# A change to a kernel

A Trainium2 kernel in raw Bass. Each change is traced through the code before it is run; then its result is given, and at the end why.

## The inputs

From the reference program:

~~~python
kernel_name = 'mk_audio_tower_d2_tok_aud1d768_r4_79a2a0'
~~~

The reference program's inputs, by name, type and shape:

~~~text
x: float32 [32, 40000]
L0_tok_mel_filters: float32 [40, 51]
L0_tok_dct: float32 [13, 40]
L0_tok_w_proj: float32 [13, 192]
L0_tok_b_proj: float32 [192]
L0_attn_w_qkv: float32 [576, 192]
L0_attn_b_qkv: float32 [576]
L0_attn_w_proj: float32 [192, 192]
L0_attn_b_proj: float32 [192]
L0_ffn_ln1_g: float32 [192]
L0_ffn_ln1_b: float32 [192]
L0_ffn_qkv_w: float32 [192, 576]
L0_ffn_proj_w: float32 [192, 192]
L0_ffn_proj_b: float32 [192]
L0_ffn_ln2_g: float32 [192]
L0_ffn_ln2_b: float32 [192]
L0_ffn_gate_w: float32 [192, 8]
L0_ffn_gate_b: float32 [8]
L0_ffn_w1: float32 [8, 192, 768]
L0_ffn_b1: float32 [8, 768]
L0_ffn_w2: float32 [8, 768, 192]
L0_ffn_b2: float32 [8, 192]
L1_attn_w_key: float32 [512, 192]
L1_attn_w_value: float32 [512, 192]
L1_attn_w_query: float32 [512, 192]
L1_attn_w_gate: float32 [8, 192]
L1_attn_w_out: float32 [192, 512]
L1_ffn_switch_w: float32 [192, 8]
L1_ffn_switch_b: float32 [8]
L1_ffn_w1: float32 [8, 192, 768]
L1_ffn_b1: float32 [8, 768]
L1_ffn_w2: float32 [8, 768, 192]
L1_ffn_b2: float32 [8, 192]
~~~

## The kernel

This version passes the check below. Parts that the changes do not touch are left out, as marked.

~~~python
# ... lines 1 to 4 stand in the diff
F32 = mybir.dt.float32
BF16 = mybir.dt.bfloat16
I32 = mybir.dt.int32
I16 = mybir.dt.int16
ALU = mybir.AluOpType
ACT = mybir.ActivationFunctionType
AX = mybir.AxisListType
RMAX = bass.bass_isa.ReduceOp.max
B, AUDIO, HOP, FRAME = 32, 40000, 160, 100
S = 1 + (AUDIO - FRAME) // HOP
TR = S // 2
N = B * S
NT = N // TR
BINS = FRAME // 2 + 1
FILTERS, MFCC = 40, 13
D = 192
DH = D // 2
HEADS, HD = 12, 16
GROUPS = HEADS // 4
HPB = 32
PAIRS = HEADS // 2
QK = 2 * GROUPS * 128
QKV = QK + D
# ... lines 28 to 37 left out
BIG = 3.0e38
BITS = 28
MEM_HEADS, MEM = 8, 512
DECAY = 0.95
PARTS_Q, PARTS_K = (0, 0, 0, 1, 1, 2), (0, 1, 2, 0, 1, 0)
STACK = len(PARTS_Q) * HD
# ... lines 44 to 57 left out
    def sb(self, name, shape, dt=F32):
        return self.ctx.enter_context(self.nc.sbuf_tensor(self.prefix + name, shape, dt))
    def ps(self, name, shape, dt=F32):
        return self.ctx.enter_context(self.nc.psum_tensor(self.prefix + name, shape, dt))
    def sem(self, name):
        self.sems.append(self.ctx.enter_context(self.nc.semaphore(self.prefix + name)))
        return self.sems[-1]
class Chain:
    def __init__(self, eng, sem):
        self.eng, self.sem, self.n, self.base = eng, sem, 0, 0
    def start(self, base):
        self.base, self.n = base, 0
    def of(self, ins):
        self.n += 1
        ins.then_inc(self.sem, 1)
        return ins
    def sync(self):
        self.eng.wait_ge(self.sem, self.base + self.n)
    def link(self, ins):
        self.of(ins)
        self.sync()
class Row:
    def __init__(self, b, u, k, first=False):
        self.b, self.u, self.k, self.first = b, u, k, first
def rows(eng, body):
    with eng.Fori(0, B // 2) as i:
        for u in range(2):
            body(Row(i * 2 + u, u, i))
def rows_skewed(eng, first, step, last):
    first(Row(0, 0, 0))
    with eng.Fori(0, B // 2 - 1) as i:
        step(Row(i * 2 + 1, 1, i), Row(i * 2, 0, i))
        step(Row(i * 2 + 2, 0, i + 1), Row(i * 2 + 1, 1, i))
    end = Row(B - 1, 1, B // 2 - 1)
    step(end, Row(B - 2, 0, B // 2 - 1))
    last(end)
def load_store_rows(sp, load, store):
    load(Row(0, 0, 0, first=True))
    load(Row(1, 1, 0, first=True))
# ... lines 97 to 102 left out
def rows_deep(eng, step, depth, n=B):
# ... lines 104 to 122 left out
        self.passed = c.sem(name + "ln_passed")
        self.rstd_ready = c.sem(name + "rstd_ready")
def inverse_root(nc, pool, ln, n):
    pool.wait_ge(ln.ve_ready, n + 1)
    nc.gpsimd.tensor_tensor(ln.rstd[0:TR, :], ln.ve[0:TR, :], ln.half[0:TR, :], ALU.pow).then_inc(ln.rstd_ready, 1)
# ... lines 128 to 136 left out
def norm_apply(nc, dve, src, dst, ln, n):
    dve.wait_ge(ln.rstd_ready, n + 1)
    for t in range(2):
        last = nc.vector.tensor_scalar(dst[0:TR, t, :], src[0:TR, t, :], ln.mv[0:TR, t, 0:1], ln.rstd[0:TR, t:t + 1],
                                       ALU.subtract, ALU.mult)
    return last
# ... lines 143 to 146 left out
def par(keep, name, p=128):
    i = PAR[name]
    return keep["par"][0:p, i:i + 1]
class Scalars:
    def __init__(self, nc, ch, tile, first):
        self.nc, self.ch, self.tile, self.at = nc, ch, tile, first
# ... lines 153 to 180 left out
    both = [s.tt(s.tt(e[:, 0:1], e[:, 1:2], ALU.max), e[:, 2:3], ALU.max) for e in (top, low)]
    s1 = s.scale(*both)
    inv1 = s.inverse(s1, out=col("inv1"))
    zero1 = s.round(s.tt(both[1], inv1, ALU.mult))
    most1 = s.ts(zero1, -1.0, ALU.mult, 255.0, ALU.add)
    s.ts(most1, MAGIC, ALU.add, out=col("top1"))
# ... lines 187 to 190 left out
    s.ts(inv2, s1, ALU.mult, out=cols("ratio_q"))
# ... lines 192 to 199 left out
    s.tt(unit, inv, ALU.mult, out=col("c_a"))
# ... lines 201 to 213 left out
    s.tt(c_int, s.tt(b_half, b_half, ALU.mult), ALU.subtract, out=col("c_rest"))
# ... lines 215 to 217 left out
    scale = s.ts(s.scale(extrema[:, 0:1], extrema[:, 1:2]), 1.0, ALU.mult, out=col(name + "_scale"))
# ... lines 219 to 230 left out
        last = nc.tensor.matmul(ps[0:TR, t, 0:width], xT[:, 1, t * TR:t * TR + TR], w[:, 1, 0:width],
                                start=False, stop=True)
    return last
def project_heads(nc, ps, w, xT, slot, m):
    nc.tensor.matmul(ps[:, slot, 0:S], w[0:DH, 0, m * 128:m * 128 + 128], xT[0:DH, 0, :], start=True, stop=False)
    return nc.tensor.matmul(ps[:, slot, 0:S], w[0:DH + 1, 1, m * 128:m * 128 + 128], xT[:, 1, :], start=False, stop=True)
def project_values(nc, ps, w, xT):
    for t in range(2):
        nc.tensor.matmul(ps[0:TR, t, 0:D], xT[0:DH, 0, t * TR:t * TR + TR], w[0:DH, 0, QK:QKV], start=True, stop=False)
        last = nc.tensor.matmul(ps[0:TR, t, 0:D], xT[:, 1, t * TR:t * TR + TR], w[0:DH + 1, 1, QK:QKV],
                                start=False, stop=True)
    return last
def setup_pass(nc, io, keep):
    with ExitStack() as stack:
        c = Ctx(nc, stack, "setup_")
        amax = c.sb("amax", [128, 2, QKV])
        scale = c.sb("scale", [128, QKV])
# ... lines 248 to 255 left out
        names = ["ident", "padmask", "falling", "tile_start"]
# ... lines 257 to 261 left out
        def _(sp):
            for n in names:
                sp.dma_start(keep[n][:], io[n]).then_inc(loaded, 16)
            sp.dma_start(keep["wqkv"][:], io["wqkv"]).then_inc(loaded, 16)
# ... lines 266 to 283 left out
        def _(dve):
# ... lines 285 to 298 left out
            for h in range(2):
                ch.link(nc.vector.tensor_tensor(keep["wqkv"][0:DH, h, :], q[0:DH, h, :], scale[0:DH, :], ALU.mult))
# ... lines 301 to 303 left out
            ch.link(nc.vector.tensor_copy(keep["identb"][:], keep["ident"][:]))
            ch.link(nc.vector.tensor_copy(keep["tri"][:], tri[:]))
def token_pass(nc, io, keep):
    with ExitStack() as stack:
# ... lines 308 to 315 left out
        dct = c.sb("dct", [FILTERS, MFCC])
        wtok = c.sb("wtok", [MFCC + 1, D])
# ... lines 318 to 327 stand in the diff
        ps_h = c.ps("ps_h", [128, 2, 256])
        ps_xT = c.ps("ps_xT", [128, 2, 256])
        ps_qk = c.ps("ps_qk", [128, 6, 256])
        ps_v = c.ps("ps_v", [128, 2, 256])
# ... lines 332 to 343 left out
        passed = c.sem("passed")
        h1_done = c.sem("h1_done")
        h1_stored = [c.sem(f"h1_stored{u}") for u in range(2)]
        xn_ready = c.sem("xn_ready")
# ... lines 348 to 356 stand in the diff
        scalars = c.sem("scalars")
        n_wload = 4
        block = stack.enter_context(nc.Block())
        @block.sync
        def _(sp):
# ... lines 362 to 365 left out
            def load(r):
                b, u = r.b, r.u
                if not r.first:
                    sp.wait_ge(frT_ps, b - 1)
                    sp.sem_inc(passed, 1)
                src = io["x"][b].rearrange("(t p s) -> p t s", t=2, p=TR)[:, :, 0:FRAME]
                sp.dma_start(frames[0:TR, u, :, :], src).then_inc(frames_in[u], 16)
            def store(r):
                b, u = r.b, r.u
                sp.wait_ge(h1_done, b + 2)
                sp.dma_start(io["h1"][b], h1[0:TR, u, :, :]).then_inc(h1_stored[u], 16)
                sp.wait_ge(xnT_ready, b + 1)
                sp.dma_start(io["xnT"][b], xnT[0:DH, u, :, :]).then_inc(xnT_stored[u], 16)
            load_store_rows(sp, load, store)
            for u in range(2):
                sp.wait_ge(h1_stored[u], 16 + 8 * B)
                sp.wait_ge(xnT_stored[u], 16 + 8 * B)
        @block.tensor
        def _(pe):
            pe.wait_ge(loaded, 16 * n_wload)
            pe.wait_ge(inited, 3)
            def front(r):
# ... lines 388 to 404 left out
                def project():
                    pe.wait_ge(mfcc_ready, b + 1)
                    pe.wait_ge(h1_done, b + 1)
                    for t in range(2):
                        last = nc.tensor.matmul(ps_h[0:TR, t, 0:D], mfcc[:, t * TR:t * TR + TR], wtok[:], start=True, stop=True)
                    last.then_inc(h_ps, 1)
                return [transposes, spectrum, filters, cepstrum, project]
            def back(r):
                b, u = r.b, r.u
                def transposes():
                    pe.wait_ge(xn_ready, b + 1)
# ... lines 416 to 439 stand in the diff
                act.sem_inc(xnT_stored[u], 16)
            act.wait_ge(inited, 3)
            def front(r):
# ... lines 443 to 448 left out
                nc.scalar.activation(logmel[:], ps_mel[0:FILTERS, 0, 0:S], ACT.Ln, bias=tiny[0:FILTERS, :]).then_inc(log_ready, 1)
                act.wait_ge(mfcc_ps, b + 1)
                nc.scalar.activation(mfcc[0:MFCC, :], ps_mel[0:MFCC, 1, 0:S], ACT.Copy).then_inc(mfcc_ready, 1)
            def back(r):
                b, u = r.b, r.u
# ... lines 454 to 463 stand in the diff
            nc.gpsimd.memset(mfcc[:], 1.0).then_inc(inited, 1)
            pool.wait_ge(ln.half_ready, 1)
            def body(r):
                b, u = r.b, r.u
# ... lines 468 to 529 stand in the diff
    with ExitStack() as stack:
        c = Ctx(nc, stack, "quant_")
        xnT = c.sb("xnT", [DH + 1, 2, 2, S])
        x1 = c.sb("x1", [128, 6, S])
        v1 = c.sb("v1", [128, 2, D])
        i1 = c.sb("i1", [128, 6, S], BF16)
        j1 = c.sb("j1", [128, 2, D], BF16)
        x2 = c.sb("x2", [128, 6, S])
        v2 = c.sb("v2", [128, 2, D])
        qk = c.sb("qk", [128, 2, 6, S], BF16)
        v = c.sb("v", [128, 2, 2, D], BF16)
        row_max = c.sb("row_max", [128, 2, 2 * HEADS])
        least = c.sb("least", [128, PAIRS])
        ext = c.sb("ext", [128, 2])
        acc = c.sb("acc", [128, 2])
        extrema = c.sb("extrema", [128, 2])
        ps_qk = c.ps("ps_qk", [128, 6, 256])
        ps_v = c.ps("ps_v", [128, 2, 256])
        ps_s = c.ps("ps_s", [128, 2, 2, 2, 256])
        passed = c.sem("passed")
# ... lines 550 to 555 stand in the diff
        i1_ready = c.sem("i1_ready")
        x2_ready = c.sem("x2_ready")
        qk_ready = c.sem("qk_ready")
        v_ready = c.sem("v_ready")
        scores_ps = c.sem("scores_ps")
        pair_done = c.sem("pair_done")
        row_max_ready = c.sem("row_max_ready")
        chain = c.sem("chain")
        acc_ready = c.sem("acc_ready")
        all_ready = c.sem("all_ready")
        scalars = c.sem("scalars")
# ... lines 567 to 597 stand in the diff
                pe.wait_ge(pair_done, r.b * PAIRS + (p + 1))
                for e in range(2):
                    g, at = (2 * p + e) // 4, HPB * ((2 * p + e) % 4)
                    for t in range(2):
# ... lines 602 to 633 stand in the diff
            pool.wait_ge(acc_ready, 1)
            nc.gpsimd.partition_all_reduce(extrema[:], acc[:], 128, RMAX).then_inc(all_ready, 1)
        @block.vector
        def _(dve):
            ch = Chain(dve, chain)
            ch.of(nc.vector.memset(acc[:, 0:1], -BIG))
            ch.of(nc.vector.memset(acc[:, 1:2], BIG))
            ch.sync()
            def first_quantiser(r):
                dve.wait_ge(x1_done, r.b + 2)
                nc.vector.tensor_scalar(i1[:], x1[:], par(keep, "top1"), MAGIC, ALU.min, ALU.subtract)
                dve.wait_ge(v1_done, r.b + 2)
                nc.vector.tensor_scalar(j1[0:TR], v1[0:TR], par(keep, "top1", TR), MAGIC, ALU.min, ALU.subtract)\
# ... lines 647 to 659 stand in the diff
                nc.vector.tensor_reduce(least[0:TR, p:p + 1], s_, AX.XYZ, ALU.min).then_inc(pair_done, 1)
            def row_end(r):
                ch.sync()
                dve.wait_ge(pair_done, r.b * PAIRS + (PAIRS + 2))
                nc.vector.tensor_reduce(ext[0:TR, 0:1], row_max[0:TR, r.u, :], AX.X, ALU.max).then_inc(row_max_ready, 1)
                ch.of(nc.vector.tensor_reduce(ext[0:TR, 1:2], least[0:TR, :], AX.X, ALU.min))
                ch.sync()
                dve.wait_ge(row_max_ready, r.b + 1)
                ch.of(nc.vector.tensor_tensor(acc[0:TR, 0:1], acc[0:TR, 0:1], ext[0:TR, 0:1], ALU.max))
# ... lines 669 to 694 stand in the diff
def lagged(r, before, p, lag):
    if p >= lag:
        return r, p - lag
    return (before, PAIRS + p - lag) if before is not None else None
def integer_softmax_pass(nc, io, keep):
    with ExitStack() as stack:
        c = Ctx(nc, stack, "isoft_")
        unit = [128, 2, 2, 2, S]
        qk = c.sb("qk", [128, 2, 6, S], BF16)
        v = c.sb("v", [128, 2, 2, D], BF16)
        vf = c.sb("vf", [128, 2, 2, HEADS, HD + 1])
        maxima = c.sb("maxima", [128, B, 2 * HEADS])
        rounded = c.sb("rounded", [128, B, 2 * HEADS])
        steps = c.sb("steps", [128, B, 2 * HEADS], BF16)
# ... lines 709 to 721 left out
        ext = c.sb("ext", [128, 2])
        acc = c.sb("acc", [128, 2])
        extrema = c.sb("extrema", [128, 2])
# ... lines 725 to 734 left out
        v_ready = c.sem("v_ready")
        mcol_ready = c.sem("mcol_ready")
        passed = c.sem("passed")
# ... lines 738 to 752 left out
        stored = [c.sem(f"stored{u}") for u in range(2)]
        chain = c.sem("chain")
        acc_ready = c.sem("acc_ready")
        all_ready = c.sem("all_ready")
# ... lines 757 to 759 left out
        def _(sp):
            sp.dma_start(maxima[0:TR], io["row_max"].rearrange("b p h -> p b h")).then_inc(maxima_in, 16)
            def load(r):
                if not r.first:
                    sp.wait_ge(scores_ps, r.b * PAIRS - PAIRS)
                    sp.sem_inc(passed, 1)
                    sp.wait_ge(v_ready, r.b - 1)
                    sp.sem_inc(passed, 1)
                sp.dma_start(qk[:, r.u], io["qk"][r.b]).then_inc(rows_in[r.u], 16)
                sp.dma_start(v[0:TR, r.u], io["v"][r.b]).then_inc(rows_in[r.u], 16)
            def store(r):
                sp.wait_ge(o_ready, r.b + 1)
                sp.dma_start(io["o"][r.b], o[0:TR, r.u]).then_inc(stored[r.u], 16)
            load_store_rows(sp, load, store)
            for u in range(2):
                sp.wait_ge(stored[u], 16 + 8 * B)
        @block.tensor
        def _(pe):
            pe.sem_inc(unit_pv, 2)
            pe.sem_inc(pv_done, 2)
            def scores(r, p):
# ... lines 781 to 783 left out
                pe.wait_ge(d0_done, r.b * PAIRS + (p + 1))
# ... lines 785 to 790 left out
                for e in range(2):
                    g, at = (2 * p + e) // 4, HPB * ((2 * p + e) % 4)
                    for i in range(2):
                        last = nc.tensor.matmul(ps_s[0:TR, p % 2, e, i, 0:S],
                                                qk[at:at + HPB, r.u, GROUPS + g, i * TR:i * TR + TR],
                                                qk[at:at + HPB, r.u, g, :], start=True, stop=True)
                last.then_inc(scores_ps, 1)
            def values(r, p):
                if p == 0:
                    pe.wait_ge(v_ready, r.b + 1)
                    pe.wait_ge(o_read, r.b + 1)
                pe.wait_ge(e_done, r.b * PAIRS + (p + 3))
# ... lines 803 to 811 left out
                if p == PAIRS - 1:
                    pe.wait_ge(unit_pv, r.b * PAIRS + (PAIRS + 2))
                    pe.sem_inc(pv_done, 1)
# ... lines 815 to 824 stand in the diff
            act.sem_inc(e_done, 2)
            act.sem_inc(o_read, 2)
# ... lines 827 to 829 left out
            nc.scalar.activation(rounded[0:TR], maxima[0:TR], ACT.Identity, scale=par(keep, "c_a", TR),
                                 bias=keep["magic"][0:TR, :]).then_inc(rounded_ready, 1)
            def quantise(r, p):
                n = r.b * PAIRS + (p + 1)
                act.wait_ge(scores_ps, n)
                nc.scalar.activation(t[0:TR, p % 2], ps_s[0:TR, p % 2, :, :, 0:S], ACT.Identity,
                                     scale=par(keep, "c_a", TR), bias=keep["magic"][0:TR, :]).then_inc(t_ready, 1)
            def round_k(r, p):
                act.wait_ge(kf_ready, r.b * PAIRS + (p + 1))
                nc.scalar.activation(k[0:TR, p % 2], kf[0:TR, p % 2], ACT.Identity,
                                     bias=keep["magic"][0:TR, :]).then_inc(k_ready, 1)
            def square(r, p):
                act.wait_ge(rem_ready, r.b * PAIRS + (p + 1))
                nc.scalar.activation(sq[0:TR, p % 2], rem[0:TR, p % 2], ACT.Square,
                                     bias=par(keep, "b_half", TR)).then_inc(sq_ready, 1)
            def step(r, before):
                for p in range(PAIRS):
                    quantise(r, p)
                    for f, lag in ((round_k, 1), (square, 2)):
                        at = lagged(r, before, p, lag)
                        if at:
                            f(*at)
            def last(r):
                round_k(r, PAIRS - 1)
                square(r, PAIRS - 2)
                square(r, PAIRS - 1)
            rows_skewed(act, lambda r: step(r, None), step, last)
        @block.gpsimd
        def _(pool):
# ... lines 859 to 861 left out
            def prepare(r):
# ... lines 863 to 868 left out
                last.then_inc(v_ready, 1)
            def divide(r, p):
                pool.wait_ge(d_ready, r.b * PAIRS + (p + 1))
# ... lines 872 to 874 left out
            def power(r, p):
                pool.wait_ge(k_ready, r.b * PAIRS + (p + 1))
# ... lines 877 to 887 left out
            def first(r):
                prepare(r)
                work(r, None, range(mid))
            def step(r, before):
                prepare(r)
                work(before, None, range(mid, PAIRS))
                work(r, before, range(mid))
            def last(r):
                work(r, None, range(mid, PAIRS))
                power(r, PAIRS - 1)
# ... lines 898 to 967 left out
            def last(r):
                remainder(r, PAIRS - 1)
                exponential(r, PAIRS - 2)
                exponential(r, PAIRS - 1)
                ch.start(r.b * per_row + ahead)
                normalise(r)
# ... lines 974 to 984 left out
        scale = c.sb("scale", [128, D])
        bias = c.sb("bias", [128, D])
        scaled = c.sb("scaled", [128, 2, 2, D])
        y = c.sb("y", [128, 2, 2, D])
        ext = c.sb("ext", [128, 2])
        acc = c.sb("acc", [128, 2])
        extrema = c.sb("extrema", [128, 2])
# ... lines 992 to 994 left out
        passed = c.sem("passed")
# ... lines 996 to 1003 left out
        stored = [c.sem(f"stored{u}") for u in range(2)]
        chain = c.sem("chain")
        acc_ready = c.sem("acc_ready")
        all_ready = c.sem("all_ready")
# ... lines 1008 to 1012 left out
            def load(r):
                if not r.first:
                    sp.wait_ge(x_ready, r.b - 1)
                    sp.sem_inc(passed, 1)
                sp.dma_start(o[0:TR, r.u], io["o"][r.b]).then_inc(o_in[r.u], 16)
            def store(r):
                sp.wait_ge(y_ready, r.b + 1)
                sp.dma_start(io["y"][r.b], y[0:TR, r.u]).then_inc(stored[r.u], 16)
# ... lines 1021 to 1032 left out
            def project(r):
                pe.wait_ge(oiT_ready, r.b + 1)
                pe.wait_ge(scaled_done, r.b + 1)
                for t in range(2):
                    for h in range(2):
                        last = nc.tensor.matmul(ps_y[0:TR, r.u, t, 0:D], oiT[:, r.u, h, t * TR:t * TR + TR],
                                                keep["wp"][:, h, :], start=(h == 0), stop=(h == 1))
                last.then_inc(y_ps, 1)
            def step(r, before):
                transposes(r)
                project(before)
# ... lines 1044 to 1059 left out
            def step(r, before):
                scale_in(r)
                copy(before)
# ... lines 1063 to 1095 left out
            def step(r, before):
                round_in(r)
                finish(before)
# ... lines 1099 to 1102 left out
def softmax_attention_pass(nc, io, keep):
    with ExitStack() as stack:
# ... lines 1105 to 1110 left out
        h1 = c.sb("h1", [128, 2, 2, D])
# ... lines 1112 to 1119 left out
        part = [c.sb(f"part_{n}", [128, 2, 2, D], BF16) for n in "hml"]
        stacks = c.sb("stacks", [128, 2, 2, HEADS, len(PARTS_Q), HD], BF16)
        qk = c.sb("qk", [STACK, 2, 2, HEADS, 2, TR], BF16)
# ... lines 1123 to 1129 left out
        x2 = c.sb("x2", [128, 2, D])
# ... lines 1131 to 1134 left out
        ln1, ln2, ln3 = (NormTiles(c, f"n{i}_") for i in range(1, 4))
# ... lines 1136 to 1140 left out
        ps_v = ps_k[:].rearrange("p (t d) -> p t d", t=2)
# ... lines 1142 to 1145 left out
        V_JOB = 4
# ... lines 1147 to 1149 left out
        passed = c.sem("passed")
# ... lines 1151 to 1153 left out
        stored = [c.sem(f"stored{u}") for u in range(2)]
# ... lines 1155 to 1178 left out
        x2_ready = c.sem("x2_ready")
# ... lines 1180 to 1238 left out
            def scores(r, h):
                if h == 0:
                    pe.wait_ge(k_done, r.b * K_JOBS + (K_JOBS + 1))
                pe.wait_ge(p_done, unit(r, h) + 1)
                for t in range(2):
                    last = nc.tensor.matmul(ps_s[0:TR, h % 2, t, 0:S], qk[:, r.u, 0, h, t, :],
                                            qk[:, r.u, 1, h].rearrange("p t s -> p (t s)"), start=True, stop=True)
                last.then_inc(scores_ps, 1)
# ... lines 1247 to 1417 left out
            def step(r, q1, b1, b2):
                for row, ln in ((r, ln1), (r, ln2), (b2, ln3)):
                    if row is not None:
                        inverse_root(nc, pool, ln, row.b)
                if r is not None:
                    stack(r)
# ... lines 1424 to 1575 left out
        first = c.sb("first", [128, NT])
# ... lines 1577 to 1585 left out
        chain = c.sem("chain")
# ... lines 1587 to 1589 left out
        stored = c.sem("stored")
# ... lines 1591 to 1637 left out
        passed = c.sem("passed")
        block = stack.enter_context(nc.Block())
        per_row = 32 * choices
        @block.sync
        def _(sp):
            def load(r):
                if not r.first:
                    sp.wait_ge(sent[r.u], r.k * per_row)
                    sp.sem_inc(passed, 1)
                sp.dma_start(x[0:TR, r.u], io[source][r.b]).then_inc(rows_in[r.u], 16)
                sp.dma_start(slots[0:TR, r.u], io["slots"][r.b][:, 0:2 * choices]).then_inc(rows_in[r.u], 16)
# ... lines 1649 to 1672 left out
        b2 = c.sb("b2", [128, EXPERTS, D])
# ... lines 1674 to 1685 left out
        passed = c.sem("passed")
# ... lines 1687 to 1695 left out
        stored = [c.sem(f"stored{u}") for u in range(2)]
# ... lines 1697 to 1727 left out
                    last = nc.tensor.transpose(ps_x[0:DH, i, 0:SLOTS], x[:, r.u, i * DH:i * DH + DH], keep["ident"][:])
# ... lines 1729 to 1807 left out
def memory_pass(nc, io, keep):
    with ExitStack() as stack:
# ... lines 1810 to 1835 left out
        ln1, ln2 = NormTiles(c, "n1_"), NormTiles(c, "n2_")
# ... lines 1837 to 1843 left out
        passed = c.sem("passed")
        rows_in = [c.sem(f"rows_in{u}") for u in range(2)]
        outputs_in = [c.sem(f"outputs_in{u}") for u in range(2)]
        stored = [c.sem(f"stored{u}") for u in range(2)]
# ... lines 1848 to 1904 left out
        def _(pe):
# ... lines 1906 to 1908 left out
            def project(ps, w, m):
                for half in range(2):
                    last = nc.tensor.matmul(ps, w[:, half, m * 128:m * 128 + 128], xT[:, half, :],
                                            start=(half == 0), stop=(half == 1))
                return last
# ... lines 1914 to 1953 left out
            def step(r, b1, b2):
                for h in range(MEM_HEADS):
# ... lines 1956 to 1971 left out
                    if b2 is not None and h == 6:
                        pe.wait_ge(logits_done, b2.b + 1)
                        pe.wait_ge(x5_ready, b2.b + 2)
                        turn_tokens(nc, ps_c, x5[:, b2.u], ident).then_inc(x5T_ps, 1)
# ... lines 1976 to 1980 left out
        def _(act):
# ... lines 1982 to 1990 left out
            def remember():
# ... lines 1992 to 1998 left out
                nc.scalar.activation(gate[0:TR], ps_s[0:TR, 0, :].rearrange("p (t e) -> p t e", t=2)[:, :, 0:MEM_HEADS],
                                     ACT.Exp, scale=-1.0).then_inc(gate_exp, 1)
# ... lines 2001 to 2016 left out
            rows_deep(act, step, 3)
        @block.gpsimd
        def _(pool):
            nc.gpsimd.memset(x5T[DH:DH + 1], 1.0).then_inc(ones_ready, 1)
            pool.wait_ge(ones_ready, 1)
            for ln in (ln1, ln2):
# ... lines 2023 to 2028 stand in the diff
                        pool.sem_inc(passed, 1)
                    pool.wait_ge(rows_in[a.u], a.k * 48 + 48)
                    pool.sem_inc(passed, 1)
                    for i in range(4):
# ... lines 2033 to 2041 stand in the diff
            cha, chc = Chain(dve, chain_a), Chain(dve, chain_c)
            a_count, c_count = 9, 4
            dve.wait_ge(loaded, 16 * len(loads))
            def remember():
                dve.wait_ge(gate_exp, 1)
                ch = Chain(dve, gate_exp)
# ... lines 2048 to 2065 left out
            def stage_a(r, h):
                if h == 0:
# ... lines 2068 to 2073 left out
                    for n in range(2):
                        for t in range(2):
                            ins = nc.vector.scalar_tensor_tensor(
# ... lines 2077 to 2084 left out
                if h == 2:
                    dve.wait_ge(xT_ps, r.b + 1)
                    norm_apply(nc, dve, h3, xl, ln1, r.b).then_inc(xl_ready, 1)
# ... lines 2088 to 2108 left out
            def step(r, b1, b2):
                for h in range(MEM_HEADS):
                    if b2 is not None:
                        stage_c(b2, h)
                    if b1 is not None:
                        weigh(b1, h)
                    if r is not None:
                        stage_a(r, h)
# ... lines 2117 to 2127 left out
        first = c.sb("first", [128, NT])
# ... lines 2129 to 2143 left out
        chain = c.sem("chain")
# ... lines 2145 to 2150 left out
        stored = c.sem("stored")
# ... lines 2152 to 2236 left out
        part = c.sb("part", [128, 2, 2, D])
# ... lines 2238 to 2241 left out
        stored = [c.sem(f"stored{u}") for u in range(2)]
        passed = c.sem("passed")
# ... lines 2244 to 2256 left out
            def store(r):
                sp.wait_ge(out_ready, r.b + 1)
                sp.sem_inc(passed, 1)
                sp.dma_start(io["out"][r.b].rearrange("(t p) d -> p t d", t=2), out[0:TR, r.u]).then_inc(stored[r.u], 16)
# ... lines 2261 to 2309 left out
        keep = {
            "ident": c.sb("ident", [128, 128]),
            "identb": c.sb("identb", [128, 128], BF16),
            "padmask": c.sb("padmask", [128, 1]),
            "magic": c.sb("magic", [128, 1]),
            "tri": c.sb("tri", [128, 128], BF16),
# ... lines 2316 to 2319 left out
            "par": c.sb("par", [128, 128]),
            "wqkv": c.sb("wqkv", [DH + 1, 2, QKV]),
# ... lines 2322 to 2338 left out
def halves(w, bias=None):
# ... lines 2340 to 2351 left out
    w1, b1, w2, b2 = (x[prefix + n] for n in names)
# ... lines 2353 to 2365 left out
    padmask = np.where(np.arange(128) % HPB < HD, 0.0, BIG)[:, None]
# ... lines 2367 to 2413 left out
    io = {n: nc.dram_tensor(f"in_{n}", a.shape, mybir.dt.from_np(a.dtype), kind="ExternalInput").ap()
          for n, a in arrays.items()}
# ... lines 2416 to 2419 left out
~~~

## The check

Each version is built for the chip and then run in the instruction-level simulator with its race detector on. The run must end, and the outputs must be finite and agree with the reference within bounds. A version can fail by a data race, a semaphore race, a deadlock, NaN or inf, wrong values, a read of memory that it has not written, or a refusal by the build. The simulator fills memory that was never written with NaN and refuses most reads of bytes that still belong to an earlier tile.

## Change 1, to the kernel above

~~~diff
--- before.py
+++ after.py
@@ -1,4 +1,5 @@
 from contextlib import ExitStack
+from itertools import zip_longest
 import numpy as np
 import concourse.bass as bass
 from concourse import mybir
@@ -318,10 +319,11 @@
         tiny = c.sb("tiny", [128, 1])
         h1 = c.sb("h1", [128, 2, 2, D])
         ln = NormTiles(c)
-        xn = c.sb("xn", [128, 2, D])
+        xn = c.sb("xn", [128, 2, 2, D])
         xnT = c.sb("xnT", [DH + 1, 2, 2, S])
-        ext = c.sb("ext", [128, 6])
-        acc = c.sb("acc", [128, 6])
+        ext = c.sb("ext", [128, 10])
+        acc = c.sb("acc", [128, 10])
+        merged = c.sb("merged", [128, 6])
         extrema = c.sb("extrema", [128, 6])
         ps_fr = c.ps("ps_fr", [128, 2, 256])
         ps_mel = c.ps("ps_mel", [128, 2, 256])
@@ -348,9 +350,10 @@
         xT_ps = c.sem("xT_ps")
         xnT_ready = c.sem("xnT_ready")
         xnT_stored = [c.sem(f"xnT_stored{u}") for u in range(2)]
-        qkv_ps = c.sem("qkv_ps")
-        qkv_free = c.sem("qkv_free")
-        chain = c.sem("chain")
+        part_ps = c.sem("part_ps")
+        part_done = c.sem("part_done")
+        chain_f = c.sem("chain_f")
+        chain_b = c.sem("chain_b")
         pads_out = c.sem("pads_out")
         acc_ready = c.sem("acc_ready")
         all_ready = c.sem("all_ready")
@@ -416,24 +419,27 @@
                     for half_ in range(2):
                         for t in range(2):
                             last = nc.tensor.transpose(ps_xT[0:DH, half_, t * TR:t * TR + TR],
-                                                       xn[0:TR, t, half_ * DH:half_ * DH + DH], keep["ident"][0:TR, 0:TR])
+                                                       xn[0:TR, u, t, half_ * DH:half_ * DH + DH], keep["ident"][0:TR, 0:TR])
                     last.then_inc(xT_ps, 1)
-                def heads(g):
+                def heads(pair, part):
                     def do():
-                        if g == 0:
+                        if part == 0:
                             pe.wait_ge(xnT_ready, b + 1)
-                            pe.wait_ge(qkv_free, b + 1)
-                        for m in (2 * g, 2 * g + 1):
-                            project_heads(nc, ps_qk, keep["wqkv"], xnT[:, u], m, m)
+                        pe.wait_ge(part_done, b * 4 + (part + 1))
+                        for m in (2 * pair, 2 * pair + 1):
+                            last = project_heads(nc, ps_qk, keep["wqkv"], xnT[:, u], m, m)
+                        last.then_inc(part_ps, 1)
                     return do
                 def values():
-                    project_values(nc, ps_v, keep["wqkv"], xnT[:, u]).then_inc(qkv_ps, 1)
-                return [transposes, heads(0), heads(1), heads(2), values]
-            def mixed(r, before):
-                for f, g in zip(back(before), front(r)):
-                    f()
-                    g()
-            rows_skewed(pe, lambda r: [f() for f in front(r)], mixed, lambda r: [f() for f in back(r)])
+                    pe.wait_ge(part_done, b * 4 + 2)
+                    project_values(nc, ps_v, keep["wqkv"], xnT[:, u]).then_inc(part_ps, 1)
+                return [transposes, heads(0, 0), values, heads(1, 2), heads(2, 3)]
+            def step(r, b1, b2):
+                for f, g in zip_longest(back(b2) if b2 is not None else [], front(r) if r is not None else []):
+                    for job in (f, g):
+                        if job is not None:
+                            job()
+            rows_deep(pe, step, 3)
         @block.scalar
         def _(act):
             for u in range(2):
@@ -454,10 +460,12 @@
                 act.wait_ge(xT_ps, b + 1)
                 act.wait_ge(xnT_stored[u], r.k * 16 + 16)
                 nc.scalar.activation(xnT[0:DH, u, :, :], ps_xT[0:DH, :, 0:S], ACT.Copy).then_inc(xnT_ready, 1)
-            def mixed(r, before):
-                back(before)
-                front(r)
-            rows_skewed(act, front, mixed, back)
+            def step(r, b1, b2):
+                if b2 is not None:
+                    back(b2)
+                if r is not None:
+                    front(r)
+            rows_deep(act, step, 3)
         @block.gpsimd
         def _(pool):
             nc.gpsimd.memset(ln.half[:], -0.5).then_inc(ln.half_ready, 1)
@@ -468,62 +476,61 @@
                 inverse_root(nc, pool, ln, b)
             rows(pool, body)
             pool.wait_ge(acc_ready, 1)
-            nc.gpsimd.partition_all_reduce(extrema[:], acc[:], 128, RMAX).then_inc(all_ready, 1)
+            nc.gpsimd.partition_all_reduce(extrema[:], merged[:], 128, RMAX).then_inc(all_ready, 1)
         @block.vector
         def _(dve):
-            ch = Chain(dve, chain)
+            chf, chb = Chain(dve, chain_f), Chain(dve, chain_b)
             for u in range(2):
                 dve.sem_inc(h1_stored[u], 16)
             dve.sem_inc(h1_done, 1)
-            dve.sem_inc(qkv_free, 1)
+            dve.sem_inc(part_done, 4)
             nc.vector.memset(tiny[:], 1e-6).then_inc(inited, 1)
-            ch.of(nc.vector.memset(ext[:, 0:3], -BIG))
-            ch.of(nc.vector.memset(ext[:, 3:6], BIG))
-            ch.of(nc.vector.memset(acc[:, 0:3], -BIG))
-            ch.of(nc.vector.memset(acc[:, 3:6], BIG))
+            for tile in (ext, acc):
+                chb.of(nc.vector.memset(tile[:, 0:5], -BIG))
+                chb.of(nc.vector.memset(tile[:, 5:10], BIG))
             nc.vector.memset(xnT[DH:DH + 1, :, :, :], 1.0).then_inc(inited, 1)
-            ch.sync()
-            ahead, in_front, in_back = 4, 4, 5
+            chb.sync()
+            ahead, in_front, in_back = 4, 4, 6
             def front(r):
                 b, u = r.b, r.u
+                chf.start(b * in_front)
                 dve.wait_ge(h_ps, b + 1)
                 dve.wait_ge(h1_stored[u], r.k * 16 + 16)
                 nc.vector.tensor_copy(h1[0:TR, u, :, :], ps_h[0:TR, :, 0:D]).then_inc(h1_done, 1)
                 dve.wait_ge(h1_done, b + 2)
-                norm_stats(nc, dve, ch, h1[:, u], ln)
-                norm_apply(nc, dve, h1[:, u], xn, ln, b).then_inc(xn_ready, 1)
+                norm_stats(nc, dve, chf, h1[:, u], ln)
+                norm_apply(nc, dve, h1[:, u], xn[:, u], ln, b).then_inc(xn_ready, 1)
+                assert chf.n == in_front
             def back(r):
                 b, u = r.b, r.u
-                dve.wait_ge(qkv_ps, b + 1)
-                for op, at in ((ALU.max, 0), (ALU.min, 3)):
-                    ch.of(nc.vector.tensor_reduce(ext[:, at:at + 2], ps_qk[:, :, 0:S].rearrange("p (a g) s -> p a g s", a=2),
-                                                  AX.XY, op))
-                    last = nc.vector.tensor_reduce(ext[0:TR, at + 2:at + 3], ps_v[0:TR, :, 0:D], AX.XY, op)
-                    if op == ALU.max:
-                        ch.of(last)
-                    else:
-                        last.then_inc(qkv_free, 1)
-                ch.sync()
-                dve.wait_ge(qkv_free, b + 2)
-                ch.of(nc.vector.tensor_tensor(acc[:, 0:3], acc[:, 0:3], ext[:, 0:3], ALU.max))
-                ch.of(nc.vector.tensor_tensor(acc[:, 3:6], acc[:, 3:6], ext[:, 3:6], ALU.min))
-                ch.sync()
-            def mixed(r, before):
-                ch.start(r.b * (in_front + in_back) + (ahead - in_back))
-                back(before)
-                front(r)
-                assert ch.n == in_front + in_back
-            def first(r):
-                front(r)
-                assert ch.n == ahead + in_front
-            def last(r):
-                ch.start(ahead + B * in_front + (B - 1) * in_back)
-                back(r)
-            rows_skewed(dve, first, mixed, last)
-            nc.vector.tensor_scalar(acc[:, 0:2], acc[:, 0:2], keep["padmask"][:, 0:1], None, ALU.subtract).then_inc(pads_out, 1)
-            nc.vector.tensor_scalar(acc[:, 3:5], acc[:, 3:5], keep["padmask"][:, 0:1], None, ALU.add).then_inc(pads_out, 1)
+                chb.start(b * in_back + ahead)
+                for n, (source, p, at) in enumerate(((ps_qk[:, 0:2, 0:S], 128, 0), (ps_v[0:TR, :, 0:D], TR, 2),
+                                                     (ps_qk[:, 2:4, 0:S], 128, 3), (ps_qk[:, 4:6, 0:S], 128, 1))):
+                    axes, w = (AX.X, 2) if at == 3 else (AX.XY, 1)
+                    dve.wait_ge(part_ps, b * 4 + (n + 1))
+                    chb.of(nc.vector.tensor_reduce(ext[0:p, at:at + w], source, axes, ALU.max))
+                    nc.vector.tensor_reduce(ext[0:p, at + 5:at + 5 + w], source, axes, ALU.min).then_inc(part_done, 1)
+                chb.sync()
+                dve.wait_ge(part_done, b * 4 + 8)
+                chb.of(nc.vector.tensor_tensor(acc[:, 0:5], acc[:, 0:5], ext[:, 0:5], ALU.max))
+                chb.of(nc.vector.tensor_tensor(acc[:, 5:10], acc[:, 5:10], ext[:, 5:10], ALU.min))
+                chb.sync()
+                assert chb.n == in_back
+            def step(r, b1, b2):
+                if b2 is not None:
+                    back(b2)
+                if r is not None:
+                    front(r)
+            rows_deep(dve, step, 3)
+            chb.start(B * in_back + ahead)
+            chb.link(nc.vector.tensor_tensor(merged[:, 0:2], acc[:, 0:2], acc[:, 3:5], ALU.max))
+            chb.link(nc.vector.tensor_tensor(merged[:, 3:5], acc[:, 5:7], acc[:, 8:10], ALU.min))
+            chb.link(nc.vector.tensor_copy(merged[:, 2:3], acc[:, 2:3]))
+            chb.link(nc.vector.tensor_copy(merged[:, 5:6], acc[:, 7:8]))
+            nc.vector.tensor_scalar(merged[:, 0:2], merged[:, 0:2], keep["padmask"][:, 0:1], None, ALU.subtract).then_inc(pads_out, 1)
+            nc.vector.tensor_scalar(merged[:, 3:5], merged[:, 3:5], keep["padmask"][:, 0:1], None, ALU.add).then_inc(pads_out, 1)
             dve.wait_ge(pads_out, 2)
-            nc.vector.tensor_scalar(acc[:, 3:6], acc[:, 3:6], -1.0, None, ALU.mult).then_inc(acc_ready, 1)
+            nc.vector.tensor_scalar(merged[:, 3:6], merged[:, 3:6], -1.0, None, ALU.mult).then_inc(acc_ready, 1)
             dve.wait_ge(all_ready, 1)
             quantisers_qkv(nc, dve, Chain(dve, scalars), keep["par"], extrema)
 def quantise_pass(nc, io, keep):
@@ -550,6 +557,7 @@
         inited = c.sem("inited")
         xnT_in = [c.sem(f"xnT_in{u}") for u in range(2)]
         stored = [c.sem(f"stored{u}") for u in range(2)]
+        max_stored = [c.sem(f"max_stored{u}") for u in range(2)]
         qkv_ps = c.sem("qkv_ps")
         x1_done = c.sem("x1_done")
         v1_done = c.sem("v1_done")
@@ -567,31 +575,40 @@
         block = stack.enter_context(nc.Block())
         @block.sync
         def _(sp):
-            def load(r):
-                if not r.first:
-                    sp.wait_ge(qkv_ps, r.b - 1)
+            def step(l, a, r, b1):
+                if l is not None:
+                    if not (isinstance(l.b, int) and l.b < 2):
+                        sp.wait_ge(qkv_ps, l.b - 1)
+                        sp.sem_inc(passed, 1)
+                    sp.dma_start(xnT[0:DH, l.u, :, :], io["xnT"][l.b]).then_inc(xnT_in[l.u], 16)
+                if r is not None:
+                    sp.wait_ge(qk_ready, r.b + 1)
                     sp.sem_inc(passed, 1)
-                sp.dma_start(xnT[0:DH, r.u, :, :], io["xnT"][r.b]).then_inc(xnT_in[r.u], 16)
-            def store(r):
-                sp.wait_ge(qk_ready, r.b + 1)
-                sp.dma_start(io["qk"][r.b], qk[:, r.u, :, :]).then_inc(stored[r.u], 16)
-                sp.wait_ge(v_ready, r.b + 1)
-                sp.dma_start(io["v"][r.b], v[0:TR, r.u, :, :]).then_inc(stored[r.u], 16)
-                sp.wait_ge(row_max_ready, r.b + 1)
-                sp.dma_start(io["row_max"][r.b], row_max[0:TR, r.u, :]).then_inc(stored[r.u], 16)
-            load_store_rows(sp, load, store)
+                    sp.dma_start(io["qk"][r.b], qk[:, r.u, :, :]).then_inc(stored[r.u], 16)
+                    sp.wait_ge(v_ready, r.b + 1)
+                    sp.sem_inc(passed, 1)
+                    sp.dma_start(io["v"][r.b], v[0:TR, r.u, :, :]).then_inc(stored[r.u], 16)
+                if b1 is not None:
+                    sp.wait_ge(row_max_ready, b1.b + 1)
+                    sp.sem_inc(passed, 1)
+                    sp.dma_start(io["row_max"][b1.b], row_max[0:TR, b1.u, :]).then_inc(max_stored[b1.u], 16)
+            rows_deep(sp, step, 4)
             for u in range(2):
-                sp.wait_ge(stored[u], 48 + 24 * B)
+                sp.wait_ge(stored[u], 32 + 16 * B)
+                sp.wait_ge(max_stored[u], 16 + 8 * B)
         @block.tensor
         def _(pe):
             pe.wait_ge(inited, 1)
-            def project(r):
-                pe.wait_ge(xnT_in[r.u], r.k * 16 + 16)
-                pe.wait_ge(x1_done, r.b + 1)
-                for m in range(6):
-                    project_heads(nc, ps_qk, keep["wqkv"], xnT[:, r.u], m, m)
-                pe.wait_ge(v1_done, r.b + 1)
-                project_values(nc, ps_v, keep["wqkv"], xnT[:, r.u]).then_inc(qkv_ps, 1)
+            def project(r, n):
+                if n < 3:
+                    if n == 0:
+                        pe.wait_ge(xnT_in[r.u], r.k * 16 + 16)
+                        pe.wait_ge(x1_done, r.b + 1)
+                    for m in (2 * n, 2 * n + 1):
+                        project_heads(nc, ps_qk, keep["wqkv"], xnT[:, r.u], m, m)
+                else:
+                    pe.wait_ge(v1_done, r.b + 1)
+                    project_values(nc, ps_v, keep["wqkv"], xnT[:, r.u]).then_inc(qkv_ps, 1)
             def scores(r, p):
                 if p == 0:
                     pe.wait_ge(qk_ready, r.b + 1)
@@ -602,32 +619,35 @@
                         last = nc.tensor.matmul(ps_s[0:TR, p % 2, e, t, 0:S], qk[at:at + HPB, r.u, g, t * TR:t * TR + TR],
                                                 qk[at:at + HPB, r.u, GROUPS + g, :], start=True, stop=True)
                 last.then_inc(scores_ps, 1)
-            def step(r, before):
-                scores(before, 0)
-                scores(before, 1)
-                project(r)
-                for p in range(2, PAIRS):
-                    scores(before, p)
-            rows_skewed(pe, project, step, lambda r: [scores(r, p) for p in range(PAIRS)])
+            def step(a, r, b1):
+                for p in range(PAIRS):
+                    if b1 is not None:
+                        scores(b1, p)
+                    if a is not None and 1 <= p < 5:
+                        project(a, p - 1)
+            rows_deep(pe, step, 3)
         @block.scalar
         def _(act):
             act.sem_inc(x1_done, 1)
             act.sem_inc(v1_done, 1)
             act.sem_inc(pair_done, 2)
             for u in range(2):
-                act.sem_inc(stored[u], 48)
-            def body(r):
-                magic, inv1 = keep["magic"], par(keep, "inv1")
-                act.wait_ge(qkv_ps, r.b + 1)
-                nc.scalar.activation(x1[:], ps_qk[:, :, 0:S], ACT.Identity, scale=inv1, bias=magic[:]).then_inc(x1_done, 1)
-                nc.scalar.activation(v1[0:TR], ps_v[0:TR, :, 0:D], ACT.Identity, scale=par(keep, "inv1", TR),
-                                     bias=magic[0:TR, :]).then_inc(v1_done, 1)
-                act.wait_ge(i1_ready, r.b + 1)
-                nc.scalar.activation(x2[:, 0:3, :], i1[:, 0:3, :], ACT.Identity, scale=par(keep, "ratio_q"), bias=magic[:])
-                nc.scalar.activation(x2[:, 3:6, :], i1[:, 3:6, :], ACT.Identity, scale=par(keep, "ratio_k"), bias=magic[:])
-                nc.scalar.activation(v2[0:TR], j1[0:TR], ACT.Identity, scale=par(keep, "ratio_v", TR),
-                                     bias=magic[0:TR, :]).then_inc(x2_ready, 1)
-            rows(act, body)
+                act.sem_inc(stored[u], 32)
+                act.sem_inc(max_stored[u], 16)
+            magic, inv1 = keep["magic"], par(keep, "inv1")
+            def step(a, r, b1):
+                if r is not None:
+                    act.wait_ge(i1_ready, r.b + 1)
+                    nc.scalar.activation(x2[:, 0:3, :], i1[:, 0:3, :], ACT.Identity, scale=par(keep, "ratio_q"), bias=magic[:])
+                    nc.scalar.activation(x2[:, 3:6, :], i1[:, 3:6, :], ACT.Identity, scale=par(keep, "ratio_k"), bias=magic[:])
+                    nc.scalar.activation(v2[0:TR], j1[0:TR], ACT.Identity, scale=par(keep, "ratio_v", TR),
+                                         bias=magic[0:TR, :]).then_inc(x2_ready, 1)
+                if a is not None:
+                    act.wait_ge(qkv_ps, a.b + 1)
+                    nc.scalar.activation(x1[:], ps_qk[:, :, 0:S], ACT.Identity, scale=inv1, bias=magic[:]).then_inc(x1_done, 1)
+                    nc.scalar.activation(v1[0:TR], ps_v[0:TR, :, 0:D], ACT.Identity, scale=par(keep, "inv1", TR),
+                                         bias=magic[0:TR, :]).then_inc(v1_done, 1)
+            rows_deep(act, step, 3)
         @block.gpsimd
         def _(pool):
             nc.gpsimd.memset(xnT[DH:DH + 1, :, :, :], 1.0).then_inc(inited, 1)
@@ -647,13 +667,15 @@
                     .then_inc(i1_ready, 1)
             def second_quantiser(r):
                 dve.wait_ge(x2_ready, r.b + 1)
-                dve.wait_ge(stored[r.u], r.k * 48 + 48)
+                dve.wait_ge(stored[r.u], r.k * 32 + 32)
                 nc.vector.tensor_scalar(qk[:, r.u, 0:3, :], x2[:, 0:3, :], par(keep, "top_q"), MAGIC, ALU.min, ALU.subtract)
                 nc.vector.tensor_scalar(qk[:, r.u, 3:6, :], x2[:, 3:6, :], par(keep, "top_k"), MAGIC, ALU.min, ALU.subtract)\
                     .then_inc(qk_ready, 1)
                 nc.vector.tensor_scalar(v[0:TR, r.u], v2[0:TR], par(keep, "top_v", TR), MAGIC, ALU.min, ALU.subtract)\
                     .then_inc(v_ready, 1)
             def pair(r, p):
+                if p == 0:
+                    dve.wait_ge(max_stored[r.u], r.k * 16 + 16)
                 dve.wait_ge(scores_ps, r.b * PAIRS + (p + 1))
                 s_ = ps_s[0:TR, p % 2, :, :, 0:S]
                 ch.of(nc.vector.tensor_reduce(row_max[0:TR, r.u, 4 * p:4 * p + 4], s_, AX.X, ALU.max))
@@ -669,26 +691,20 @@
                 ch.of(nc.vector.tensor_tensor(acc[0:TR, 1:2], acc[0:TR, 1:2], ext[0:TR, 1:2], ALU.min))
                 ch.sync()
             ahead, per_row = 2, PAIRS + 3
-            def first(r):
-                first_quantiser(r)
-                second_quantiser(r)
-            def step(r, before):
-                ch.start(before.b * per_row + ahead)
-                pair(before, 0)
-                pair(before, 1)
-                first_quantiser(r)
-                pair(before, 2)
-                second_quantiser(r)
-                for p in range(3, PAIRS):
-                    pair(before, p)
-                row_end(before)
-                assert ch.n == per_row
-            def last(r):
-                ch.start(r.b * per_row + ahead)
+            def step(a, r, b1):
+                if r is not None:
+                    first_quantiser(r)
+                if b1 is not None:
+                    ch.start(b1.b * per_row + ahead)
                 for p in range(PAIRS):
-                    pair(r, p)
-                row_end(r)
-            rows_skewed(dve, first, step, last)
+                    if b1 is not None:
+                        pair(b1, p)
+                    if r is not None and p == 2:
+                        second_quantiser(r)
+                if b1 is not None:
+                    row_end(b1)
+                    assert ch.n == per_row
+            rows_deep(dve, step, 3)
             nc.vector.tensor_scalar(acc[:, 1:2], acc[:, 1:2], -1.0, None, ALU.mult).then_inc(acc_ready, 1)
             dve.wait_ge(all_ready, 1)
             quantiser_scores(nc, dve, Chain(dve, scalars), keep["par"], extrema)
@@ -815,10 +831,10 @@
             def step(r, before):
                 for p in range(PAIRS):
                     scores(r, p)
-                    at = lagged(r, before, p, 3)
+                    at = lagged(r, before, p, 4)
                     if at:
                         values(*at)
-            rows_skewed(pe, lambda r: step(r, None), step, lambda r: [values(r, p) for p in range(3, PAIRS)])
+            rows_skewed(pe, lambda r: step(r, None), step, lambda r: [values(r, p) for p in range(2, PAIRS)])
         @block.scalar
         def _(act):
             act.sem_inc(d0_done, 2)
@@ -2023,6 +2039,8 @@
                 nc.gpsimd.memset(ln.half[:], -0.5).then_inc(ln.half_ready, 1)
                 pool.wait_ge(ln.half_ready, 1)
             def step(a, r, b1, b2):
+                if r is not None:
+                    inverse_root(nc, pool, ln1, r.b)
                 if a is not None:
                     if not (isinstance(a.b, int) and a.b < 2):
                         pool.wait_ge(h3_ready, a.b - 1)
@@ -2033,9 +2051,8 @@
                         nc.gpsimd.indirect_dma_start(gathered[0:TR, a.u, i, :], None, io["slot_out"],
                                                      bass.IndirectOffsetOnAxis(ap=slots[0:TR, a.u, i:i + 1], axis=0))\
                             .then_inc(outputs_in[a.u], 16)
-                for row, ln in ((r, ln1), (b2, ln2)):
-                    if row is not None:
-                        inverse_root(nc, pool, ln, row.b)
+                if b2 is not None:
+                    inverse_root(nc, pool, ln2, b2.b)
             rows_deep(pool, step, 4)
         @block.vector
         def _(dve):
~~~

### Trace

1. Hunks in order.
 - Import of `zip_longest`.
 - Token tiles: `xn` gains a slot dimension, `ext` and `acc` grow to 10 columns, `merged` [128, 6] is new.
 - Token semaphores: `part_ps`, `part_done`, `chain_f`, `chain_b` replace `qkv_ps`, `qkv_free`, `chain`.
 - Token PE: four parts per row, back lagging front by two rows. Token ACT: same lag.
 - Token DVE: two chains, reductions per part, final merge. Pool reduces `merged`.
 - Quantise pass: `max_stored`; SP at depth 4; PE, ACT and DVE at depth 3.
 - Integer softmax PE: `values` lag 3 becomes 4.
 - Memory pass Pool: the ln1 root moves ahead of the gather.

2. Part handshake, token pass. PE waits `part_done >= b*4 + part + 1`; DVE seeds 4 and adds one per `min` reduction.
 - Row 0, part 3 waits 4: the seed meets it.
 - Row 1, part 0 waits 5, which is row 0's first reduction. Row 31, part 3 waits 128 = 4 + 30*4 + 4, row 30's last.
 - PE order is heads(0,0), values (part 1, waits `b*4 + 2`), heads(1,2), heads(2,3). DVE sources are `ps_qk 0:2`, `ps_v`, `2:4`, `4:6`, the same order.
 - The `max` read carries no `part_done`, but it precedes the `min` in DVE's strict FIFO.

3. Could PE write a bank that DVE is reading? `ps_qk` is 6*256*4 bytes = 3 banks, one per pair of m. The other five tiles take one bank each, so 8 in total. Each part is its own bank or banks, and each waits for its own reduction. The Trainium skill's PSUM page asks for guarding by bank, and this guard is by bank.

4. Lag of two and the slots.
 - DVE `front(2)` writes `xn[:, 0]`, which PE's `transposes` of row 0 reads. DVE ran `back(0)` first and waited `part_ps >= 4`, incremented after those transposes. Closed by `dve.wait_ge(part_ps, b * 4 + (n + 1))`.
 - ACT `back(2)` writes `xnT[u=0]`. It waits `xT_ps >= 3`, and PE reaches that only after all projections of row 0; the DMA read is covered by `xnT_stored[u] >= k*16+16`.
 - `ps_xT` is rewritten by row 1's transposes after PE waited `xnT_ready >= 1`.
 - `ln.mv` and `ln.rstd` are single. `norm_apply` of row 0 is complete when `norm_stats` of row 1 is issued: `front(1)` first waits `h1_done >= 3`, raised by a later DVE copy. Pool writes `rstd` only after `ve_ready >= 2`, raised by a later DVE instruction that completes after it in FIFO order.

5. Does the extra lag deadlock SP? `store(0)` waits `xnT_ready >= 1`, now produced in step 2, while PE's front of row 2 needs frames that SP may load only after `store(0)`.
 - In step 2 PE's `zip_longest` runs `transposes(0)` of back before the front job. It needs `xn_ready >= 1`, given in step 0.
 - ACT runs `back(0)` first and copies. SP then stores and loads row 2.
 - No cycle forms in either order of load and store. `h1` slot 0 is stored before that wait.

6. PE order in a steady step: T(b2), T(r), heads0, spectrum, values, filters, heads1, cepstrum, heads2, project. DVE runs `back(b2)` first in its step, and its printed front begins only at `h_ps`. Front jobs of PE wait on ACT as far as printed; the order matches the earlier zip.

7. Chains. `chain_f` has no setup increments and base `b*4`; the old assertion `ahead + in_front` shows that front adds 4. `chain_b`: 2 tiles x 2 memsets = 4 = `ahead`. Back adds 4 max and 2 acc = 6. Row 1's base is 10, matching 4 + 6. After 32 rows the total is 196, and `chb.start(B * in_back + ahead)` gives 196. Before acc, `part_done >= b*4 + 8` covers the min results.

8. Columns. ext 0 = m 0,1; 1 = m 4,5; 2 = v; 3,4 = m 2 and m 3. With GROUPS = 3, m 0..2 are q and 3..5 are k. `merged[0:2]` = max(acc[0:2], acc[3:5]) = (q01|q2, k45|k3), correct. The min side, acc 5:7 with 8:10, lines up likewise; 2 and 5 come from 2 and 7. Shapes: AX.XY over [128,2,250] gives one column, AX.X gives two. All six columns and 128 partitions of `merged` are written, since both sources were memset. In-place mask operations follow `link`s, negation follows `pads_out >= 2`, and Pool follows `acc_ready`.

9. Quantise pass, SP step s: load s, store qk/v of s-2, row_max of s-3.
 - Load s waits `qkv_ps >= s-1`, so project(s-2) has freed the slot. `qk_ready >= s-1` comes from DVE step s-1.
 - That DVE step needs `first_quantiser(s-2)`, then pairs 0..2 of s-3, whose scores sit in PE step s-1 around project(s-1). The latter needs load s-1, already issued.
 - `row_max_ready >= s-2` comes at the end of DVE step s-1. No back reference to load s+1.

10. Quantise buffers.
 - `x1` of row a overwrites what `first_quantiser(a-1)` reads: ACT's r part waits `i1_ready >= a` first.
 - `i1` of r against ACT's read of r-1: `second_quantiser(r-1)` waited `x2_ready` in the previous step.
 - `x2` of r against DVE's read of r-1: `i1_ready >= r+1` is raised by a later DVE instruction.
 - `qk[r.u]` against scores of r-2: those pairs ended in the previous DVE step, and the store is held by `stored[u] >= k*32+32`.
 - `row_max[u]`: pair 0 waits `max_stored`, whose store of b1-2 is in SP step b1+1, before DVE step b1+2 needs it.
 - Final counts: 32 + 16*32 = 544 and 16 + 16*16 = 272, both as written. The chain has 6 + 3 = 9 per row, plus 2.

11. Quantise PE and banks: `ps_qk` 3, `ps_v` 1, `ps_s` 4. project(a,0) waits `x1_done >= a+1`, and values wait `v1_done`. ACT's r part, needing only DVE's first job of the step, precedes its wait on `qkv_ps`, so DVE's `x2_ready` wait at p = 2 is met.

12. Softmax lag 4. `lagged` gives (before, p+2) for p < 4, so the tail must be 2..5, as written. Deadlock? values(n) follows scores(n+4), which needs `d0_done` of unit n+2. exponential(n+2), two units behind, may wait for values(n), but by then d0(n+2) is past. The normaliser's and `prepare`'s waits are left out; they would need only d0 of the next row's pair 1. That cannot be fully closed here.

13. Memory pass. root(ln1, r) needs outputs of r, gathered one Pool step earlier. The gather of a needs `h3_ready >= a-1`, i.e. row r-1, already done. ln2 stays last. No cycle is seen in printed lines.

14. Weighing: no printed fault. The riskiest new access is DVE's write of `xn[:, u]` two rows on, closed by the `part_ps` wait in `back`. The remaining risk lies in left-out `rows_deep` and in the softmax waits behind lag 4. The forecast is that the version passes.

Verdict before the run: it passes the check (chance of passing: 84 in 100).

### Result

The version passed the check.

## Why change 1 passed

A near version failed with a data race:

~~~text
PsumBankConflict: PSUM bank conflict (core 0): PE WRITE(tok_ps_qk) and the earlier DVE READ(tok_ps_qk) both use PSUM bank 5, partitions 0-31, and nothing orders them: the earlier instruction is DVE instruction #45 and engine PE is only synchronized with DVE instructions through #35.
Prior Instruction I-574 : DVE TensorReduce out=[dt.float32@tok_ext_set+3:[[6, 128], [1, 1]]] in=[dt.float32@tok_ps_qk_set:[[1536, 128], [256, 3], [1, 250]]] op=AluOpType.min axis=AxisListType.XY  update:S[tok_part_done]++1
[cut]
~~~

From that version to this one (the hunks that bear on the fault; 4 others are left out):

~~~diff
--- before.py
+++ after.py
@@ -421,17 +422,17 @@
                                                        xn[0:TR, u, t, half_ * DH:half_ * DH + DH], keep["ident"][0:TR, 0:TR])
                     last.then_inc(xT_ps, 1)
-                def heads(i, part):
+                def heads(pair, part):
                     def do():
                         if part == 0:
                             pe.wait_ge(xnT_ready, b + 1)
-                        pe.wait_ge(part_done, b * 3 + (part + 1))
-                        for m in range(i * GROUPS, i * GROUPS + GROUPS):
+                        pe.wait_ge(part_done, b * 4 + (part + 1))
+                        for m in (2 * pair, 2 * pair + 1):
                             last = project_heads(nc, ps_qk, keep["wqkv"], xnT[:, u], m, m)
                         last.then_inc(part_ps, 1)
                     return do
                 def values():
-                    pe.wait_ge(part_done, b * 3 + 2)
+                    pe.wait_ge(part_done, b * 4 + 2)
                     project_values(nc, ps_v, keep["wqkv"], xnT[:, u]).then_inc(part_ps, 1)
-                return [transposes, heads(0, 0), values, heads(1, 2)]
+                return [transposes, heads(0, 0), values, heads(1, 2), heads(2, 3)]
             def step(r, b1, b2):
                 for f, g in zip_longest(back(b2) if b2 is not None else [], front(r) if r is not None else []):
@@ -505,13 +505,14 @@
                 b, u = r.b, r.u
                 chb.start(b * in_back + ahead)
-                for n, (source, p, at) in enumerate(((ps_qk[:, 0:GROUPS, 0:S], 128, 0), (ps_v[0:TR, :, 0:D], TR, 2),
-                                                     (ps_qk[:, GROUPS:2 * GROUPS, 0:S], 128, 1))):
-                    dve.wait_ge(part_ps, b * 3 + (n + 1))
-                    chb.of(nc.vector.tensor_reduce(ext[0:p, at:at + 1], source, AX.XY, ALU.max))
-                    nc.vector.tensor_reduce(ext[0:p, at + 3:at + 4], source, AX.XY, ALU.min).then_inc(part_done, 1)
+                for n, (source, p, at) in enumerate(((ps_qk[:, 0:2, 0:S], 128, 0), (ps_v[0:TR, :, 0:D], TR, 2),
+                                                     (ps_qk[:, 2:4, 0:S], 128, 3), (ps_qk[:, 4:6, 0:S], 128, 1))):
+                    axes, w = (AX.X, 2) if at == 3 else (AX.XY, 1)
+                    dve.wait_ge(part_ps, b * 4 + (n + 1))
+                    chb.of(nc.vector.tensor_reduce(ext[0:p, at:at + w], source, axes, ALU.max))
+                    nc.vector.tensor_reduce(ext[0:p, at + 5:at + 5 + w], source, axes, ALU.min).then_inc(part_done, 1)
                 chb.sync()
-                dve.wait_ge(part_done, b * 3 + 6)
-                chb.of(nc.vector.tensor_tensor(acc[:, 0:3], acc[:, 0:3], ext[:, 0:3], ALU.max))
-                chb.of(nc.vector.tensor_tensor(acc[:, 3:6], acc[:, 3:6], ext[:, 3:6], ALU.min))
+                dve.wait_ge(part_done, b * 4 + 8)
+                chb.of(nc.vector.tensor_tensor(acc[:, 0:5], acc[:, 0:5], ext[:, 0:5], ALU.max))
+                chb.of(nc.vector.tensor_tensor(acc[:, 5:10], acc[:, 5:10], ext[:, 5:10], ALU.min))
                 chb.sync()
                 assert chb.n == in_back
~~~

The riskiest place is the hand-over of `ps_qk` between TensorE and VectorE. One m slot is 256 fp32, or 1 KiB, so two slots fill a 2 KiB bank. The PSUM page supplies the deciding rule: two engines must be kept apart by bank and quadrant, not by address.

The near version cut the six slots into 0..2 and 3..5, so m = 2 and m = 3 shared the middle bank. The message shows bank 5 and, as the earlier access, a `min` reduction over three slots from the tile's start. That is part 0, with its output at `ext` column 3. The PE instruction is cut, but it is likely the m = 3 write in `heads(1, 2)`. Its wait, `part_done >= b * 3 + (part + 1)`, covers the previous row's part 2, not this row's part 0, so nothing ordered the pair. Row b+1's m = 2 write against row b's part 2 read of m = 3 has the same gap (not run on its own).

The passing version uses `for m in (2 * pair, 2 * pair + 1)` and reduces `0:2`, `2:4` and `4:6`. Each part then owns whole banks, and `pe.wait_ge(part_done, b * 4 + (part + 1))` names the last reader of exactly that bank. The mixed q/k pair is reduced with `AX.X` into two columns and sorted out in `merged`.

On a chip. No chip run of this version is shown, and a pass in the simulator leaves that open.

The trace in hindsight. The forecast was right. Step 3 decided it: `ps_qk` is three banks, one per pair of m, and each part waits for its own reduction. Step 8 correctly closed the price of that split, the column sorting into `merged`. Step 6 is false in two details. PE's front jobs do not wait on ACT alone: the printed `project` also waits on DVE through `pe.wait_ge(h1_done, b + 1)`. That wait is harmless, because the seed and the previous row's copy meet it. The order is also not that of the earlier zip, since `values` moved from the last back job to the third; only the alternation of back and front jobs is kept. The `part_done` value 128, chain total 196 and final counts 544 and 272 recount correctly. Steps 5 and 9 rest partly on the left-out bodies of `load_store_rows` and `rows_deep`, step 12 on left-out softmax waits, and step 13 on the unseen start value of `h3_ready`. The pass settles the deadlock doubts of 12 and 14 for the simulator only.

To carry over. When a handshake over one PSUM tile is split into parts, convert each part's slice to bytes and check that, where two parts share a 2 KiB bank and quadrant, the waits before each part's write also cover the other part's earlier reads.
